# A change to a kernel

A Trainium2 kernel in raw Bass. Each change is traced through the code before it is run; then its result is given, and at the end why.

## The inputs

The reference program's inputs, by name, type and shape:

~~~text
L0_attn_x: float32 [4, 256, 512]
L0_attn_Wq: float32 [512, 512]
L0_attn_Wk: float32 [128, 512]
L0_attn_Wv: float32 [128, 512]
L0_attn_Wo: float32 [512, 512]
L0_ffn_W1: float32 [512, 2048]
L0_ffn_fc1_bias: float32 [2048]
L0_ffn_W2: float32 [2048, 512]
L0_ffn_fc2_bias: float32 [512]
L1_attn_w_qkv: float32 [768, 512]
L1_attn_b_qkv: float32 [768]
L1_attn_w_dense: float32 [512, 512]
L1_attn_b_dense: float32 [512]
L1_ffn_w12: float32 [1024, 512]
L1_ffn_b12: float32 [1024]
L1_ffn_w3: float32 [512, 512]
L1_ffn_b3: float32 [512]
~~~

## The kernel

This version passes the check below. Parts that the changes do not touch are left out, as marked.

~~~python
from contextlib import ExitStack
import numpy as np
import concourse.bass as bass
from concourse import mybir
F32 = mybir.dt.float32
F32R = mybir.dt.float32r
BF16 = mybir.dt.bfloat16
ALU = mybir.AluOpType
ACT = mybir.ActivationFunctionType
AX = mybir.AxisListType
P = 128
B, T, D = 4, 256, 512
HD = 16
NH, NKV = 32, 8
REP = NH // NKV
KT = D // P
QKV = (NH + 2 * NKV) * HD
S = 4
UH = NH // S
TT = T // P
NT = B * TT
HALF = B * T // 2
HT = HALF // P
ROWS = 96
MROW = 4 * HD
EPS = 1e-5
SCALES = (1.0 / 4.0, 1.0 / 16.0)
MASKED = -1e38
CHUNKS = (2048 // P, 512 // P)
ACC = (0, 1, 2, 6)
HID = (5, 4, 3, 7)
def attention_start(L):
    n0, u0 = B * L, B * S * L
    o = [("ln", n0), ("xn", n0, 0), ("xn", n0, 1), ("store_xn", n0)]
    for pair in (2, 0):
        o += [("qkv", n0, pair), ("store", n0, pair)]
    o += [("load_km", n0, 0), ("load_q", n0, 0), ("load_q", n0, 1),
          ("qkv", n0, 1), ("store", n0, 1), ("load_ke", n0, 0),
          ("stats", L, 1), ("ln", n0 + 1), ("stats", L, 2), ("v", n0), ("xn", n0 + 1, 0), ("xn", n0 + 1, 1), ("store_xn", n0 + 1),
          ("stats", L, 3), ("load_km", n0, 1), ("load_ke", n0, 1)]
    for pair, u in ((0, u0), (1, u0 + 1)):
        o += [("qkv", n0 + 1, pair), ("store", n0 + 1, pair)]
        o += [("m", u, i) for i in range(8)]
    k = o.index(("m", u0 + 1, 3))
    o = o[:k] + [("mt", u0), ("mrow", u0)] + o[k:] + [("load_q", n0, 2), ("load_q", n0, 3)]
    return [x for x in o if x[0] != "stats" or L == 0]
def attention_order(L):
    n0, u0, u1 = B * L, B * S * L, B * S * (L + 1)
    o = []
    for u in range(u0, u1):
        n, s = divmod(u, S)
        b = n - n0
        more = b < B - 1
        for i in range(8):
            if i == 0:
                if s == 0 and b > 0:
                    o += [("load_ke", n, 1), ("load_q", n, 3)]
                if s > 1 and more:
                    o += [("load_q", n + 1, s - 1)]
                if s == 2 and more:
                    o += [("load_km", n + 1, 1), ("load_ke", n + 1, 0)]
                if s > 0 and not more:
                    o += [("load_xf", L, s - 1)]
            o += [("st", u, i)]
            if u + 2 < u1:
                o += [("m", u + 2, i)]
            if i == 1 and u > u0:
                o += [("pv", u - 1, 1)]
            if i == 2 and s == 0 and b > 0:
                o += [("v", n)]
            if i == 2 and u + 1 < u1:
                o += [("mt", u + 1), ("mrow", u + 1)]
            if i == 3 and s == 1 and more:
                o += [("load_km", n + 1, 0), ("load_q", n + 1, 0)]
            if i in (2, 3, 4, 5) and u > u0:
                o += [("norm", u - 1, i - 2)]
            if i == 5:
                o += [("pv", u, 0)]
            if more and (s, i) == (0, 3):
                o += [("qkv", n + 1, 2), ("store", n + 1, 2)]
            if b > 0 and more and (s, i) == (0, 6):
                o += [("qkv", n + 1, 0), ("store", n + 1, 0)]
            if b > 0 and more and (s, i) == (2, 2):
                o += [("qkv", n + 1, 1), ("store", n + 1, 1)]
            if b > 0 and (s, i) in ((1, 1), (1, 4)):
                o += [("wo", n - 1, i // 4)]
            if b + 2 < B:
                if (s, i) == (2, 6):
                    o += [("ln", n + 2)]
                if (s, i) in ((3, 1), (3, 4)):
                    o += [("xn", n + 2, i // 4)]
                if (s, i) == (3, 4):
                    o += [("store_xn", n + 2)]
            if not more:
                for at, x in {(2, 3): ("up", 0), (2, 5): ("up", 1), (2, 7): ("down", 0)}.items():
                    if at == (s, i):
                        o += [("split", L) + x]
                if (s, i) == (3, 4):
                    o += [("up", L, 0)]
    o += [("load_xf", L, 3), ("pv", u1 - 1, 1)]
    o += [("norm", u1 - 1, k) for k in range(4)]
    last = [("hidden", L, 0), ("wo", n0 + B - 1, 0), ("wo", n0 + B - 1, 1)]
    return o + ([("up", L, 1)] + last if L == 0 else last + [("up", L, 1)])
def ffn_order(L):
    C = CHUNKS[L]
    o = []
    start = attention_start(1) if L == 0 else []
    for c in range(2 * C + 1):
        if c < 2 * C:
            if c > 1:
                o += [("up", L, c)]
            if c > 0:
                o += [("hidden", L, c)]
            if c + 2 < 2 * C:
                o += [("split", L, "up", c + 2)]
        late = [x for x in start if x[0] == "load_q" and x[2] > 1]
        if L == 0 and c >= 2 * C - 8:
            fills = [x for x in start if x not in late]
            k = c - (2 * C - 8)
            share = -(-len(fills) // 8)
            o += fills[share * k:share * k + share // 2]
        if c + 1 < 2 * C:
            o += [("split", L, "down", c + 1)]
        if c >= 1:
            if (c - 1) % C == 0:
                o += [("bias", L, (c - 1) // C)]
            o += [("down", L, c - 1)]
            if (c - 1) % C == C - 1:
                h = (c - 1) // C
                o += [("add", L, h)]
                o += [("stats", 1, h)] if L == 0 else [("out", h)]
        if L == 0 and c >= 2 * C - 8:
            o += fills[share * k + share // 2:share * k + share]
        if L == 0 and c == 2 * C - 1:
            o += late
        if L == 0 and 2 * C - 14 <= c < 2 * C - 10:
            o += [("split", 1, "attn", c - (2 * C - 14))]
    return o
def program_order():
    o = [("stats", 0, 0)]
    start = attention_start(0)
    k = start.index(("qkv", 0, 2))
    o += start[:k] + [("split", 0, "attn", 0), ("split", 0, "attn", 1)] + start[k:]
    k = o.index(("qkv", 1, 0))
    o = o[:k] + [("split", 0, "attn", 2), ("split", 0, "attn", 3)] + o[k:]
    for L in range(2):
        o += attention_order(L) + ffn_order(L)
    return o
def work_banks(order, wk):
    bank, before, last = {}, {}, {}
    beside, turn = False, 0
    for x in order:
        if x[0] == "mt" and x[1] % (B * S) == B * S - 1:
            beside = True
        if x == ("st", B * S, 0):
            beside = False
        if x in wk:
            if beside:
                k = 3 if x[0] == "mt" and x[1] % (B * S) == B * S - 1 else (3, 7)[turn % 2]
            else:
                k = 3 + turn % 3
            turn += 1
            bank[x], before[x] = k, last.get(k)
            last[k] = x
    return bank, before
def numbered(order, *kinds):
    return {x: k for k, x in enumerate(x for x in order if x[0] in kinds)}
def build(nc, x_in, attn_w, up_w, down_w, up_b, qkv_b, out_b, rope, out):
    order = program_order()
    wk = numbered(order, "m", "mt", "xn", "qkv", "v", "wo")
    cp = numbered(order, "xn", "qkv")
    sp = numbered(order, "split")
# ... lines 173 to 175 left out
    ups = numbered(order, "up")
    downs = numbered(order, "down")
    adds = numbered(order, "add")
    bank_of, before = work_banks(order, wk)
    units_done, hidden_done, count = {}, {}, {"pv": 0, "hidden": 0}
    for x in order:
        if x[0] == "hidden" or x[0] == "pv" and x[2] == 1:
            count[x[0]] += 1
        if x in wk:
            units_done[x], hidden_done[x] = count["pv"], count["hidden"]
    hips = {x: k for k, x in enumerate(x for x in order if x[0] == "qkv" and x[1] >= B)}
    qscr = nc.dram_tensor("q_parts", (2 * B, S, 2 * HD, UH * T), F32, kind="Internal").ap()
    kscr = nc.dram_tensor("k_parts", (2 * B, 4, HD, NKV * T), F32, kind="Internal").ap()
    xscr = nc.dram_tensor("xn_parts", (2, 2, P, 2 * KT, HALF), F32, kind="Internal").ap()
    with ExitStack() as ctx:
        def sb(name, shape, dt=F32):
            return ctx.enter_context(nc.sbuf_tensor(name, shape, dt))
        def sem(name):
            return ctx.enter_context(nc.semaphore(name))
        banks = ctx.enter_context(nc.psum_tensor("banks", [P, 8, 512], F32))
        x_res = sb("x_res", [P, NT, D])
        w_qkv = sb("w_qkv", [P, 2, KT, QKV], F32R)
        w_out = sb("w_out", [P, 2, S, D], F32R)
        raw = sb("raw", [P, 2, 1536])
        w_up = sb("w_up", [P, 2, 2, 1024], F32R)
        w_down = sb("w_down", [P, 2, 2, 512], F32R)
        xn = sb("xn", [P, TT, D])
        xnT = sb("xnT", [P, 2, KT, T], F32R)
# ... lines 204 to 247 left out
        raw_loaded = [sem(f"raw_loaded{k}") for k in range(2)]
        hi_split = sem("hi_split")
        lo_split = sem("lo_split")
# ... lines 251 to 254 left out
        wk_filled = sem("wk_filled")
        wk_copied = sem("wk_copied")
        wk_emptied = sem("wk_emptied")
# ... lines 258 to 266 left out
        o_turned = sem("o_turned")
# ... lines 268 to 271 left out
        ctx_lo = sem("ctx_lo")
# ... lines 273 to 277 left out
        xf_loaded = [sem(f"xf_loaded{k}") for k in range(2)]
        up_done = sem("up_done")
# ... lines 280 to 282 left out
        lo_done = sem("lo_done")
        bias_added = sem("bias_added")
        down_done = sem("down_done")
        added = sem("added")
        out_done = sem("out_done")
        def st_index(u, i):
            return 8 * u + i
        def unit(u):
            n, s = divmod(u, S)
            return n, s, s // 2
        def stores_in(layers, slot):
            return sum(k % 2 == slot for x, k in stg.items() if x[1] < B * layers)
        def work_bank(x):
            return bank_of[x]
        def last_fill(x, b):
            return [y for y in order[:order.index(x)] if bank_of.get(y) == b][-1]
        def stat_tiles(x):
            _, L, h = x
            w = TT if L == 0 else HT
            return range(w * h, w * h + w)
# ... lines 303 to 315 left out
        def wait_weights_free(eng, L, what, k):
            if what == "attn" and L == 1:
                eng.wait_ge(wk_filled, wk[("wo", B - 1, 1)] + 1)
            if what == "up" and L == 1 and k < 2:
                eng.wait_ge(down_done, 2 * CHUNKS[0])
            if what == "up" and ups[("up", L, k)] >= 2:
                eng.wait_ge(up_done, ups[("up", L, k)] - 1)
            if what == "down" and downs[("down", L, k)] >= 2:
                eng.wait_ge(down_done, downs[("down", L, k)] - 1)
        IDENT, ZEROED, ONES_V, M_ROWS, ALL_MADE = 2, 3, 5, 6, 13
        block = ctx.enter_context(nc.Block())
        @block.sync
        def _(sp_):
            for b in range(B):
                sp_.dma_start(x_res[:, TT * b:TT * b + TT, :],
                              x_in[b].rearrange("(t p) d -> p t d", p=P)).then_inc(x_loaded[b], 16)
            for dst, src in ((table[:, :, :], rope), (bias_qkv[:, :], qkv_b), (bias_up[:, :], up_b)):
                sp_.dma_start(dst, src).then_inc(c_loaded, 16)
            sp_.wait_ge(made, ZEROED)
            for row in (0, 32):
                sp_.dma_start(bias_raw[row:row + 2, :, :], out_b).then_inc(c_loaded, 16)
            for x in order:
                if x[0] == "store_xn":
                    n = x[1]
                    L, b = divmod(n, B)
                    sp_.wait_ge(wk_emptied, wk[("xn", n, 1)] + 1)
                    if n >= 1:
                        sp_.wait_ge(xn_stored, 16 * n)
                    sp_.dma_start(xscr[L, b // 2, :, :, (b % 2) * T:(b % 2) * T + T],
                                  xnT[:, :, :, :].rearrange("p h k t -> p (h k) t").bitcast(F32)).then_inc(xn_stored, 16)
                if x[0] == "store":
                    _, n, pair = x
                    k = stg[x]
                    if n < B:
                        sp_.wait_ge(wk_emptied, wk[("qkv", n, pair)] + 1)
                    else:
                        sp_.wait_ge(rot_lo, hips[("qkv", n, pair)] + 1)
                    if pair < 2:
                        for j in range(2):
                            dst = qscr[n, 2 * pair + j].rearrange("(h d) (g t) -> (d g) h t", h=2, g=UH)
                            sp_.dma_start(dst, stage[:, k % 2, :, j, :].bitcast(F32)).then_inc(staged[k % 2], 16)
                    else:
                        for j in range(2):
                            dst = kscr[n].rearrange("(h e) d (g t) -> e (d g) h t", e=2, g=NKV)[j]
                            sp_.dma_start(dst, stage[:, k % 2, :, 0, :].bitcast(F32)).then_inc(staged[k % 2], 16)
                if x[0] == "load_q":
                    _, n, s = x
                    k = stg[("store", n, s // 2)]
                    sp_.wait_ge(staged[k % 2], 32 * (k // 2 + 1))
                    if n % B:
                        sp_.wait_ge(st_filled, st_index(S * (n - 1) + s, 7) + 1)
                    elif n:
                        sp_.wait_ge(up_done, ups[("up", 0, (s // 2 + 1) * CHUNKS[0] - 1)] + 1)
                    for e in range(2):
                        sp_.dma_start(big[32 * e:32 * e + 32, s, :, :].rearrange("p g t -> p (g t)").bitcast(F32),
                                      qscr[n, s]).then_inc(q_loaded[s], 16)
                if x[0] in ("load_km", "load_ke"):
                    kind, n, f = x
                    k = stg[("store", n, 2)]
                    sp_.wait_ge(staged[k % 2], 32 * (k // 2 + 1))
                    g = slice(4 * f * T, (4 * f + 4) * T)
                    buf, done = (k_max, km_loaded[f]) if kind == "load_km" else (k_exp, ke_loaded[f])
                    if n and kind == "load_km":
                        sp_.wait_ge(wk_filled, wk[("m", S * (n - 1) + 2 * f + 1, 7)] + 1)
                    elif n:
                        sp_.wait_ge(st_filled, st_index(S * (n - 1) + 2 * f + 1, 7) + 1)
                    sp_.dma_start(buf[0:4 * HD, 4 * f:4 * f + 4, :].rearrange("p g t -> p (g t)").bitcast(F32),
                                  kscr[n].rearrange("q d x -> (q d) x")[:, g]).then_inc(done, 16)
                if x[0] == "mrow":
                    u = x[1]
                    n, s, f = unit(u)
                    sp_.wait_ge(wk_emptied, wk[("mt", u)] + 1)
                    sp_.dma_start(big[MROW:MROW + 1, s, :, :].bitcast(F32),
                                  max_t[:, u % 2, :].bitcast(F32)).then_inc(m_loaded[s], 16)
                if x[0] == "load_xf":
                    _, L, e = x
                    h, part = divmod(e, 2)
                    sp_.wait_ge(xn_stored, 16 * B * (L + 1))
                    sp_.wait_ge(st_filled, st_index(S * (B * L + B - 1) + e, 7) + 1)
                    for rows in (slice(0, 64), slice(64, P)):
                        sp_.dma_start(big[rows, e, :, :].rearrange("p g t -> p (g t)").bitcast(F32),
                                      xscr[L, h, rows, part * KT:part * KT + KT].rearrange("p k t -> p (k t)")
                                      ).then_inc(xf_loaded[h], 16)
                if x[0] == "out":
                    h = x[1]
                    for t in range(HT):
                        tile = HT * h + t
                        sp_.wait_ge(added, 4 * adds[("add", 1, h)] + t + 1)
                        sp_.dma_start(out[tile // TT, (tile % TT) * P:(tile % TT) * P + P, :],
                                      x_res[:, tile, :]).then_inc(out_done, 16)
            sp_.wait_ge(out_done, 16 * NT)
        @block.gpsimd
        def _(pool):
            def load(k, x):
                src, n, _ = piece(*x[1:])
                pool.dma_start(raw[:, k % 2, 0:n], src).then_inc(raw_loaded[k % 2], 16)
            pieces = [x for x in order if x[0] == "split"]
            load(0, pieces[0])
# ... lines 414 to 444 left out
            def in_order():
                pool.wait_ge(*last[0])
            for x in order:
                if x[0] == "split" and sp[x] + 2 < len(pieces):
                    pool.wait_ge(lo_split, sp[x] + 1)
                    load(sp[x] + 2, pieces[sp[x] + 2])
                if x[0] == "norm" and x[2] == 3:
# ... lines 452 to 455 left out
                    nc.gpsimd.tensor_tensor(ctxT[:, 1, s, :], o_t[:, :], ctxT[:, 0, s, :].bitcast(F32),
                                            ALU.subtract).then_inc(ctx_lo, 1)
                    last[0] = (ctx_lo, u + 1)
                if x[0] == "qkv" and x[1] >= B:
# ... lines 460 to 475 left out
        def _(pe):
            def work(x):
                k, y = bank_of[x], before[x]
                if y:
                    pe.wait_ge(wk_emptied, wk[y] + 1)
                if k == 7 and (not y or units_done[x] > units_done[y]):
                    pe.wait_ge(o_turned, units_done[x])
                if k in (4, 5) and y and hidden_done[x] > hidden_done[y]:
                    pe.wait_ge(lo_done, hidden_done[x])
                return k
            def three(out_ap, lhs, rhs, first, last, **kw):
                for j, (a, b_) in enumerate(((0, 0), (1, 0), (0, 1))):
                    mm = nc.tensor.matmul(out_ap, lhs(a), rhs(b_), start=first and j == 0, stop=last and j == 2, **kw)
                return mm
            pe.wait_ge(made, IDENT)
            for x in order:
                if x[0] == "xn":
                    _, n, t = x
                    k = work(x)
                    pe.wait_ge(ln_done, TT * n + t + 1)
                    for c in range(KT):
                        mm = nc.tensor.transpose(banks[:, k, c * P:c * P + P], xn[:, t, c * P:c * P + P], ident[:, :])
                    mm.then_inc(wk_filled, 1)
                if x[0] == "qkv":
                    _, n, pair = x
                    k = work(x)
                    pe.wait_ge(wk_emptied, wk[("xn", n, 1)] + 1)
                    pe.wait_ge(lo_split, sp[("split", n // B, "attn", 1)] + 1)
                    for j in range(2):
                        m = (2 * pair + j) * P
                        for c in range(KT):
                            mm = three(banks[:, k, j * T:j * T + T],
                                       lambda h: w_qkv[:, h, c, m:m + P], lambda h: xnT[:, h, c, :],
                                       c == 0, c == KT - 1)
                    mm.then_inc(wk_filled, 1)
                if x[0] == "v":
                    n = x[1]
                    k = work(x)
                    pe.wait_ge(wk_copied, cp[("qkv", n, 2)] + 1)
                    for t in range(TT):
                        mm = nc.tensor.transpose(banks[:, k, t * P:t * P + P], v_t[:, t * P:t * P + P], ident[:, :])
                    mm.then_inc(wk_filled, 1)
                if x[0] == "m":
                    _, u, i = x
# ... lines 520 to 533 left out
                    if n >= B:
                        diagonal = banks[:, k, :].rearrange("p (r t) -> p r t", r=2)[:, :, t * P:t * P + P]
                        mm = nc.tensor.matmul(diagonal, identb[:, :], mask_qk[:, None, :].to_broadcast([P, 2, P]),
                                              start=False, stop=True, skip_group_check=True)
                    mm.then_inc(wk_filled, 1)
                if x[0] == "mt":
                    u = x[1]
                    n, s, f = unit(u)
                    k = work(x)
                    pe.wait_ge(wk_emptied, wk[("m", u, 7)] + 1)
                    for t in range(TT):
                        mm = nc.tensor.transpose(banks[0:UH, k, t * P:t * P + P], neg_max[:, s, t, :], ident[:, :])
                    mm.then_inc(wk_filled, 1)
                if x[0] == "st":
                    _, u, i = x
# ... lines 549 to 564 left out
                    else:
# ... lines 566 to 569 left out
                        mm = nc.tensor.matmul(part[:, :, 0:P], identb[:, :], mask_kq[:, None, :].to_broadcast([P, 2, P]),
                                              start=False, stop=True, skip_group_check=True)
                    mm.then_inc(st_filled, 1)
                if x[0] == "pv":
                    _, u, t = x
                    n, s, f = unit(u)
                    pe.wait_ge(exp_done, st_index(u, 4 * t + 3) + 1)
                    if t == 0 and u >= 2:
                        pe.wait_ge(o_turned, u - 1)
                    if x == ("pv", B * S, 0):
                        pe.wait_ge(added, NT)
                    if x == ("pv", B * S + 1, 0):
                        pe.wait_ge(wk_emptied, wk[last_fill(x, 7)] + 1)
                    if t == 0 and s == 0:
                        pe.wait_ge(wk_emptied, wk[("v", n)] + 1)
                    for g in range(4):
                        o = banks[32 * g:32 * g + 32, 6 + u % 2, :]
# ... lines 587 to 589 left out
                            p_ = p_[:, 0:2 * P].rearrange("p (r t) -> p r t", r=2)
                        mm = nc.tensor.matmul(o, v_sb[:, t, 4 * f + g, :], p_, start=t == 0, stop=t == 1,
                                              skip_group_check=True)
                    mm.then_inc(pv_done, 1)
                if x[0] == "wo":
                    _, n, t = x
                    k = work(x)
                    pe.wait_ge(ctx_lo, S * (n + 1))
                    pe.wait_ge(lo_split, sp[("split", n // B, "attn", 3)] + 1)
                    for s in range(S):
                        mm = three(banks[:, k, :], lambda h: ctxT[:, h, s, t * P:t * P + P],
                                   lambda h: w_out[:, h, s, :], s == 0, s == S - 1)
                    mm.then_inc(wk_filled, 1)
                if x[0] == "up":
                    _, L, c = x
                    h = c // CHUNKS[L]
                    pe.wait_ge(lo_split, sp[("split", L, "up", c)] + 1)
                    if c % CHUNKS[L] == 0:
                        pe.wait_ge(xf_loaded[h], 64 * (L + 1))
                    hid_banks = [HID[c % 2]] if L == 0 else [HID[2 * (c % 2)], HID[2 * (c % 2) + 1]]
                    if c < 2:
                        for k in hid_banks:
                            pe.wait_ge(wk_emptied, wk[last_fill(x, k)] + 1)
                        if 7 in hid_banks:
                            pe.wait_ge(o_turned, B * S * (L + 1))
                    else:
                        pe.wait_ge(lo_done, ups[x] - 1)
                    xf = big[:, 2 * h:2 * h + 2, :, :].rearrange("p a g t -> p (a g t)").rearrange(
                        "p (h k t) -> p h k t", h=2, k=KT)
                    for j, k in enumerate(hid_banks):
                        for q in range(KT):
                            mm = three(banks[:, k, :],
                                       lambda e: w_up[:, c % 2, e, (j * KT + q) * P:(j * KT + q) * P + P],
                                       lambda e: xf[:, e, q, :], q == 0, q == KT - 1)
                    mm.then_inc(up_done, 1)
                if x[0] == "bias":
                    _, L, h = x
                    if h == 0:
                        pe.wait_ge(exp_done, 8 * B * S * (L + 1))
                        pe.wait_ge(o_turned, B * S * (L + 1))
                    else:
                        pe.wait_ge(added, 4 * (2 * L + h))
                    pe.wait_ge(bias_split, 1)
                    for t in range(HT):
                        nc.tensor.matmul(banks[:, ACC[t], :], ones[:, :], bias_out[:, L, :],
                                         start=True, stop=False, skip_group_check=True)
                if x[0] == "down":
                    _, L, c = x
                    pe.wait_ge(lo_split, sp[("split", L, "down", c)] + 1)
                    pe.wait_ge(lo_done, downs[x] + 1)
                    for t in range(HT):
                        mm = three(banks[:, ACC[t], :], lambda h: hid_part[L][h][:, c % 2, t * P:t * P + P],
                                   lambda h: w_down[:, c % 2, h, :], False, c % CHUNKS[L] == CHUNKS[L] - 1,
                                   skip_group_check=True)
                    mm.then_inc(down_done, 1)
        @block.scalar
        def _(act):
            copies = 0
            for x in order:
                if x[0] == "split":
                    k = sp[x]
                    _, n, parts = piece(*x[1:])
                    act.wait_ge(raw_loaded[k % 2], 16 * (k // 2 + 1))
                    wait_weights_free(act, *x[1:])
                    nc.scalar.copy(parts[0], raw[:, k % 2, 0:n]).then_inc(hi_split, 1)
                if x[0] == "stats":
                    k = stt[x]
# ... lines 657 to 660 left out
                if x[0] == "xn":
                    _, n, t = x
                    act.wait_ge(wk_filled, wk[x] + 1)
                    if n and t == 0:
                        act.wait_ge(wk_filled, max(wk[("qkv", n - 1, j)] for j in range(3)) + 1)
                        act.wait_ge(xn_stored, 16 * n)
                    nc.scalar.copy(xnT[:, 0, :, t * P:t * P + P],
                                   banks[:, work_bank(x), :].rearrange("p (k t) -> p k t", k=KT)).then_inc(wk_copied, 1)
                if x[0] == "qkv":
                    _, n, pair = x
                    k = stg[("store", n, pair)]
                    w = 2 if pair < 2 else 1
                    bank = banks[:, work_bank(x), :].rearrange("p (j t) -> p j t", j=2)
                    act.wait_ge(wk_filled, wk[x] + 1)
                    if n < B:
                        if k >= 2:
                            act.wait_ge(staged[k % 2], 32 * (k // 2))
                        ins = nc.scalar.copy(stage[:, k % 2, 0, 0:w, :], bank[:, 0:w, :])
                    else:
                        if hips[x]:
                            act.wait_ge(rot_cos, hips[x])
                            act.wait_ge(wk_emptied, wk[next(y for y, k_ in hips.items() if k_ == hips[x] - 1)] + 1)
                        for j in range(w):
                            ins = nc.scalar.activation(qkv_v[:, j, :], bank[:, j, :], ACT.Identity,
                                                       bias=bias_qkv[:, 2 * pair + j:2 * pair + j + 1])
                    if pair == 2:
                        if n % B:
                            act.wait_ge(wk_filled, wk[("v", n - 1)] + 1)
                        elif n:
                            act.wait_ge(wk_filled, wk[("v", n - 1)] + 1)
                        if n < B:
                            ins = nc.scalar.copy(v_t[:, :], bank[:, 1, :])
# ... lines 693 to 699 left out
                if x[0] == "st":
# ... lines 701 to 707 left out
                    if x == ("st", B * S, 0):
                        act.wait_ge(lo_done, 2 * CHUNKS[0])
                    if u:
                        act.wait_ge(pv_done, 2 * (u - 1) + t + 1)
# ... lines 712 to 714 left out
                if x[0] == "norm" and x[2] == 3:
# ... lines 716 to 718 left out
                    if n and s == 0:
                        act.wait_ge(wk_filled, wk[("wo", n - 1, 1)] + 1)
                    nc.scalar.copy(ctxT[:, 0, s, :], o_t[:, :]).then_inc(ctx_hi, 1)
                if x[0] == "hidden":
                    _, L, c = x
                    k = ups[("up", L, c)]
                    hid_hi = hid_part[L][0]
                    act.wait_ge(up_done, k + 1)
                    act.wait_ge(c_loaded, 80)
                    cc = c % CHUNKS[L]
# ... lines 729 to 733 left out
                    if L == 0:
                        bias = bias_up[:, cc:cc + 1]
                        if k >= 2:
                            act.wait_ge(down_done, k - 1)
                            act.wait_ge(lo_done, k - 1)
                        nc.scalar.activation(hid_hi[:, c % 2, :], banks[:, HID[c % 2], :], ACT.Gelu_apprx_tanh,
                                             bias=bias).then_inc(hi_done, 1)
                        nc.scalar.activation(hid_f[:, c % 2, :], banks[:, HID[c % 2], :], ACT.Gelu_apprx_tanh,
                                             bias=bias).then_inc(full_done, 1)
                    else:
                        act.wait_ge(lo_done, k - 1)
# ... lines 745 to 752 left out
            def link(ins):
                steps[0] += 1
                ins.then_inc(stat_steps, 1)
                dve.wait_ge(stat_steps, steps[0])
# ... lines 757 to 905 left out
_PERM_HEAD = [[4 * (4 * (s // 2) + g) + 2 * (s % 2) + r for g in range(4) for r in range(2)] for s in range(S)]
def _layouts(i):
    def q_rows(head_row):
        return np.array([head_row(_PERM_HEAD[s][h]) + d for s in range(S) for d in range(HD) for h in range(UH)])
    def kd(base):
        return np.array([base(g) + d for d in range(HD) for g in range(NKV)])
    def gd(base):
        return np.array([base(g) + d for g in range(NKV) for d in range(HD)])
    def by_part(w):
        return w.T.reshape(KT, P, -1).transpose(1, 0, 2)
# ... lines 916 to 923 left out
    attn = [np.concatenate([by_part(w).reshape(P, -1), o.reshape(P, -1)], 1) for w, o in zip((w0, w1), outs)]
# ... lines 925 to 940 left out
def kernel(**inputs):
    import concourse.bacc as _bacc
    from concourse.bass_utils import run_bass_kernel_spmd as _run
    nc = _bacc.Bacc("TRN2", target_bir_lowering=False, num_devices=1)
    arrays = _layouts({k: np.asarray(v) for k, v in inputs.items()})
    a = {k: nc.dram_tensor(f"in_{k}", v.shape, F32, kind="ExternalInput").ap() for k, v in arrays.items()}
    out = nc.dram_tensor("out", (B, T, D), F32, kind="ExternalOutput").ap()
    build(nc, a["x"], [a["attn0"], a["attn1"]], [a["up0"], a["up1"]], [a["down0"], a["down1"]],
          a["up_b"], a["qkv_b"], a["out_b"], a["rope"], out)
    r = _run(nc, [{f"in_{k}": v for k, v in arrays.items()}], core_ids=[0])
    return r.results[0]["out"]
~~~

## The check

Each version is built for the chip and then run in the instruction-level simulator with its race detector on. The run must end, and the outputs must be finite and agree with the reference within bounds. A version can fail by a data race, a semaphore race, a deadlock, NaN or inf, wrong values, a read of memory that it has not written, or a refusal by the build. The simulator fills memory that was never written with NaN and refuses most reads of bytes that still belong to an earlier tile. The race detector takes semaphore waits and drains, with what follows from them, as order. Queue order serves between TensorE's matmuls and transposes, except in the row-tile case below; on another engine it does not order a compute instruction's write after an earlier compute instruction's read, whatever the distance. It also counts as data races, when nothing orders them, two engines on one PSUM bank and 32-partition quadrant, reads included; two matmuls from different row tiles of one tiling mode into one bank and quadrant; and two Pool instructions in which different Q7 cores both read or both write the same 16 partitions, the cores being counted from each operand's start partition. A wait on an engine's compute instruction covers its earlier compute instructions. Most reads of SBUF or PSUM bytes last written under another tensor's name are refused, padding included.

## Change 1, to the kernel above

~~~diff
--- before.py
+++ after.py
@@ -28,22 +28,72 @@
 MASKED = -1e38
 CHUNKS = (2048 // P, 512 // P)
 ACC = (0, 1, 2, 6)
+BESIDE = 9
 HID = (5, 4, 3, 7)
+def parts(x):
+    count = KT * (x[1] + 1) if x[0] == "up" else 4
+    return [("part", x, p) for p in range(count - 1)] + [x]
+def woven(main, side, ahead=0):
+    o, done = [], 0
+    for k, x in enumerate(main):
+        o.append(x)
+        want = len(side) * max(k + 1 - ahead, 0) // (len(main) - ahead)
+        o += side[done:want]
+        done = want
+    return o
 def attention_start(L):
     n0, u0 = B * L, B * S * L
     o = [("ln", n0), ("xn", n0, 0), ("xn", n0, 1), ("store_xn", n0)]
     for pair in (2, 0):
-        o += [("qkv", n0, pair), ("store", n0, pair)]
+        o += parts(("qkv", n0, pair)) + [("store", n0, pair)]
     o += [("load_km", n0, 0), ("load_q", n0, 0), ("load_q", n0, 1),
-          ("qkv", n0, 1), ("store", n0, 1), ("load_ke", n0, 0),
-          ("stats", L, 1), ("ln", n0 + 1), ("stats", L, 2), ("v", n0), ("xn", n0 + 1, 0), ("xn", n0 + 1, 1), ("store_xn", n0 + 1),
-          ("stats", L, 3), ("load_km", n0, 1), ("load_ke", n0, 1)]
+          ("stats", L, 1), ("ln", n0 + 1)] + parts(("qkv", n0, 1)) + [("store", n0, 1), ("load_ke", n0, 0),
+          ("xn", n0 + 1, 0), ("xn", n0 + 1, 1), ("store_xn", n0 + 1), ("stats", L, 2), ("v", n0)]
     for pair, u in ((0, u0), (1, u0 + 1)):
-        o += [("qkv", n0 + 1, pair), ("store", n0 + 1, pair)]
-        o += [("m", u, i) for i in range(8)]
-    k = o.index(("m", u0 + 1, 3))
+        proj = parts(("qkv", n0 + 1, pair)) + [("store", n0 + 1, pair)]
+        ms = [("m", u, i) for i in range(8)]
+        o += woven(ms, proj) if L == 0 else proj + ms
+        if pair == 0:
+            o += [("stats", L, 3), ("load_km", n0, 1), ("load_ke", n0, 1)]
+    k = o.index(("m", u0 + 1, 2))
     o = o[:k] + [("mt", u0), ("mrow", u0)] + o[k:] + [("load_q", n0, 2), ("load_q", n0, 3)]
     return [x for x in o if x[0] != "stats" or L == 0]
+def beside_units(n, L):
+    b = n - B * L
+    more = b < B - 1
+    at = {(s, i): [] for s in range(S) for i in range(8)}
+    def place(s, i, steps):
+        for k, x in enumerate(steps):
+            place_at = (s + (i + k) // 8, (i + k) % 8)
+            at[place_at].append(x)
+        return place_at
+    def project(s, i, pair):
+        end = place(s, i, parts(("qkv", n + 1, pair)))
+        at[end].append(("store", n + 1, pair))
+    if b > 0:
+        place(0, 2, [("v", n)])
+    if more:
+        project(0, 2, 2)
+        if b > 0:
+            place(0, 0, parts(("qkv", n + 1, 0))[2:])
+            at[0, 1].append(("store", n + 1, 0))
+            project(2, 2, 1)
+    if b > 0:
+        place(0, 6, parts(("wo", n - 1, 0)))
+        place(1, 1, parts(("wo", n - 1, 1)))
+    if b + 2 < B:
+        at[2, 6].append(("ln", n + 2))
+        at[3, 1].append(("xn", n + 2, 0))
+        at[3, 4] += [("xn", n + 2, 1), ("store_xn", n + 2)]
+        place(3, 6, parts(("qkv", n + 2, 0))[:2])
+    if not more:
+        at[2, 3].append(("split", L, "up", 0))
+        at[2, 5].append(("split", L, "up", 1))
+        at[2, 7].append(("split", L, "down", 0))
+        place(3, 0, parts(("up", L, 0)))
+        if L == 0:
+            place(3, 4, parts(("up", L, 1)))
+    return at
 def attention_order(L):
     n0, u0, u1 = B * L, B * S * L, B * S * (L + 1)
     o = []
@@ -51,6 +101,8 @@
         n, s = divmod(u, S)
         b = n - n0
         more = b < B - 1
+        if s == 0:
+            beside = beside_units(n, L)
         for i in range(8):
             if i == 0:
                 if s == 0 and b > 0:
@@ -66,8 +118,6 @@
                 o += [("m", u + 2, i)]
             if i == 1 and u > u0:
                 o += [("pv", u - 1, 1)]
-            if i == 2 and s == 0 and b > 0:
-                o += [("v", n)]
             if i == 2 and u + 1 < u1:
                 o += [("mt", u + 1), ("mrow", u + 1)]
             if i == 3 and s == 1 and more:
@@ -76,92 +126,76 @@
                 o += [("norm", u - 1, i - 2)]
             if i == 5:
                 o += [("pv", u, 0)]
-            if more and (s, i) == (0, 3):
-                o += [("qkv", n + 1, 2), ("store", n + 1, 2)]
-            if b > 0 and more and (s, i) == (0, 6):
-                o += [("qkv", n + 1, 0), ("store", n + 1, 0)]
-            if b > 0 and more and (s, i) == (2, 2):
-                o += [("qkv", n + 1, 1), ("store", n + 1, 1)]
-            if b > 0 and (s, i) in ((1, 1), (1, 4)):
-                o += [("wo", n - 1, i // 4)]
-            if b + 2 < B:
-                if (s, i) == (2, 6):
-                    o += [("ln", n + 2)]
-                if (s, i) in ((3, 1), (3, 4)):
-                    o += [("xn", n + 2, i // 4)]
-                if (s, i) == (3, 4):
-                    o += [("store_xn", n + 2)]
-            if not more:
-                for at, x in {(2, 3): ("up", 0), (2, 5): ("up", 1), (2, 7): ("down", 0)}.items():
-                    if at == (s, i):
-                        o += [("split", L) + x]
-                if (s, i) == (3, 4):
-                    o += [("up", L, 0)]
+            o += beside[s, i]
     o += [("load_xf", L, 3), ("pv", u1 - 1, 1)]
     o += [("norm", u1 - 1, k) for k in range(4)]
-    last = [("hidden", L, 0), ("wo", n0 + B - 1, 0), ("wo", n0 + B - 1, 1)]
-    return o + ([("up", L, 1)] + last if L == 0 else last + [("up", L, 1)])
+    o += [("hidden", L, 0), ("wo", n0 + B - 1, 0), ("wo", n0 + B - 1, 1)]
+    return o + ([("up", L, 1)] if L == 1 else [])
 def ffn_order(L):
     C = CHUNKS[L]
-    o = []
-    start = attention_start(1) if L == 0 else []
+    first = 2 * C - BESIDE
+    cut = L == 0
+    o, late = [], []
     for c in range(2 * C + 1):
+        part = []
+        cut = L == 0 and c >= first
         if c < 2 * C:
             if c > 1:
-                o += [("up", L, c)]
+                part += parts(("up", L, c)) if cut else [("up", L, c)]
             if c > 0:
-                o += [("hidden", L, c)]
+                part += [("hidden", L, c)]
             if c + 2 < 2 * C:
-                o += [("split", L, "up", c + 2)]
-        late = [x for x in start if x[0] == "load_q" and x[2] > 1]
-        if L == 0 and c >= 2 * C - 8:
-            fills = [x for x in start if x not in late]
-            k = c - (2 * C - 8)
-            share = -(-len(fills) // 8)
-            o += fills[share * k:share * k + share // 2]
-        if c + 1 < 2 * C:
-            o += [("split", L, "down", c + 1)]
+                part += [("split", L, "up", c + 2)]
         if c >= 1:
             if (c - 1) % C == 0:
-                o += [("bias", L, (c - 1) // C)]
-            o += [("down", L, c - 1)]
+                part += [("bias", L, (c - 1) // C)]
+            part += parts(("down", L, c - 1)) if cut else [("down", L, c - 1)]
             if (c - 1) % C == C - 1:
                 h = (c - 1) // C
-                o += [("add", L, h)]
-                o += [("stats", 1, h)] if L == 0 else [("out", h)]
-        if L == 0 and c >= 2 * C - 8:
-            o += fills[share * k + share // 2:share * k + share]
-        if L == 0 and c == 2 * C - 1:
-            o += late
-        if L == 0 and 2 * C - 14 <= c < 2 * C - 10:
-            o += [("split", 1, "attn", c - (2 * C - 14))]
+                part += [("add", L, h)]
+                part += [("stats", 1, h)] if L == 0 else [("out", h)]
+        if c + 1 < 2 * C:
+            part += [("split", L, "down", c + 1)]
+        if L == 0 and first - 6 <= c < first - 2:
+            part += [("split", 1, "attn", c - (first - 6))]
+        if cut:
+            late += part
+        else:
+            o += part
+    if L == 0:
+        start = attention_start(1)
+        tail = [x for x in start if x[0] == "load_q" and x[2] > 1]
+        o += woven(late, [x for x in start if x not in tail]) + tail
     return o
 def program_order():
     o = [("stats", 0, 0)]
     start = attention_start(0)
-    k = start.index(("qkv", 0, 2))
+    k = start.index(("part", ("qkv", 0, 2), 0))
     o += start[:k] + [("split", 0, "attn", 0), ("split", 0, "attn", 1)] + start[k:]
-    k = o.index(("qkv", 1, 0))
+    k = o.index(("m", 0, 0))
     o = o[:k] + [("split", 0, "attn", 2), ("split", 0, "attn", 3)] + o[k:]
     for L in range(2):
         o += attention_order(L) + ffn_order(L)
     return o
 def work_banks(order, wk):
-    bank, before, last = {}, {}, {}
-    beside, turn = False, 0
-    for x in order:
-        if x[0] == "mt" and x[1] % (B * S) == B * S - 1:
+    bank, before, last, taken = {}, {}, {}, set()
+    beside, recent = False, [3, 4, 5, 7]
+    for step in order:
+        x = step[1] if step[0] == "part" else step
+        if step[0] == "mt" and step[1] % (B * S) == B * S - 1:
             beside = True
-        if x == ("st", B * S, 0):
+        if step == ("st", B * S, 0):
             beside = False
-        if x in wk:
-            if beside:
-                k = 3 if x[0] == "mt" and x[1] % (B * S) == B * S - 1 else (3, 7)[turn % 2]
-            else:
-                k = 3 + turn % 3
-            turn += 1
+        if x in wk and x not in bank:
+            choice = (3, 4, 5) if not beside else (3,) if x[0] == "mt" and x[1] % (B * S) == B * S - 1 else (3, 7)
+            k = [k for k in recent if k in choice and k not in taken][0]
+            recent.remove(k)
+            recent.append(k)
             bank[x], before[x] = k, last.get(k)
             last[k] = x
+            taken.add(k)
+        if step in wk:
+            taken.remove(bank[step])
     return bank, before
 def numbered(order, *kinds):
     return {x: k for k, x in enumerate(x for x in order if x[0] in kinds)}
@@ -181,8 +215,10 @@
     for x in order:
         if x[0] == "hidden" or x[0] == "pv" and x[2] == 1:
             count[x[0]] += 1
-        if x in wk:
-            units_done[x], hidden_done[x] = count["pv"], count["hidden"]
+        y = x[1] if x[0] == "part" else x
+        if y in wk and y not in units_done:
+            units_done[y], hidden_done[y] = count["pv"], count["hidden"]
+    in_parts = {x for x in order if x[0] == "part"}
     hips = {x: k for k, x in enumerate(x for x in order if x[0] == "qkv" and x[1] >= B)}
     qscr = nc.dram_tensor("q_parts", (2 * B, S, 2 * HD, UH * T), F32, kind="Internal").ap()
     kscr = nc.dram_tensor("k_parts", (2 * B, 4, HD, NKV * T), F32, kind="Internal").ap()
@@ -327,6 +363,8 @@
         @block.sync
         def _(sp_):
             for b in range(B):
+                if b == 2:
+                    sp_.wait_ge(raw_loaded[1], 16)
                 sp_.dma_start(x_res[:, TT * b:TT * b + TT, :],
                               x_in[b].rearrange("(t p) d -> p t d", p=P)).then_inc(x_loaded[b], 16)
             for dst, src in ((table[:, :, :], rope), (bias_qkv[:, :], qkv_b), (bias_up[:, :], up_b)):
@@ -488,7 +526,15 @@
                     mm = nc.tensor.matmul(out_ap, lhs(a), rhs(b_), start=first and j == 0, stop=last and j == 2, **kw)
                 return mm
             pe.wait_ge(made, IDENT)
-            for x in order:
+            for step in order:
+                x = step[1] if step[0] == "part" else step
+                count = len(parts(x)) if x[0] in ("qkv", "wo", "up", "down") else 1
+                cut = ("part", x, 0) in in_parts
+                part = step[2] if step[0] == "part" else count - 1 if cut else None
+                opens, closes = part in (0, None), part in (count - 1, None)
+                def mine(groups):
+                    w = len(groups) // count
+                    return groups if part is None else groups[part * w:part * w + w]
                 if x[0] == "xn":
                     _, n, t = x
                     k = work(x)
@@ -498,16 +544,17 @@
                     mm.then_inc(wk_filled, 1)
                 if x[0] == "qkv":
                     _, n, pair = x
-                    k = work(x)
-                    pe.wait_ge(wk_emptied, wk[("xn", n, 1)] + 1)
-                    pe.wait_ge(lo_split, sp[("split", n // B, "attn", 1)] + 1)
-                    for j in range(2):
+                    k = work(x) if opens else work_bank(x)
+                    if opens:
+                        pe.wait_ge(wk_emptied, wk[("xn", n, 1)] + 1)
+                        pe.wait_ge(lo_split, sp[("split", n // B, "attn", 1)] + 1)
+                    for j, c in mine([(j, c) for j in range(2) for c in range(KT)]):
                         m = (2 * pair + j) * P
-                        for c in range(KT):
-                            mm = three(banks[:, k, j * T:j * T + T],
-                                       lambda h: w_qkv[:, h, c, m:m + P], lambda h: xnT[:, h, c, :],
-                                       c == 0, c == KT - 1)
-                    mm.then_inc(wk_filled, 1)
+                        mm = three(banks[:, k, j * T:j * T + T],
+                                   lambda h: w_qkv[:, h, c, m:m + P], lambda h: xnT[:, h, c, :],
+                                   c == 0, c == KT - 1)
+                    if closes:
+                        mm.then_inc(wk_filled, 1)
                 if x[0] == "v":
                     n = x[1]
                     k = work(x)
@@ -593,35 +640,38 @@
                     mm.then_inc(pv_done, 1)
                 if x[0] == "wo":
                     _, n, t = x
-                    k = work(x)
-                    pe.wait_ge(ctx_lo, S * (n + 1))
-                    pe.wait_ge(lo_split, sp[("split", n // B, "attn", 3)] + 1)
-                    for s in range(S):
+                    k = work(x) if opens else work_bank(x)
+                    if opens:
+                        pe.wait_ge(ctx_lo, S * (n + 1))
+                        pe.wait_ge(lo_split, sp[("split", n // B, "attn", 3)] + 1)
+                    for s in mine(range(S)):
                         mm = three(banks[:, k, :], lambda h: ctxT[:, h, s, t * P:t * P + P],
                                    lambda h: w_out[:, h, s, :], s == 0, s == S - 1)
-                    mm.then_inc(wk_filled, 1)
+                    if closes:
+                        mm.then_inc(wk_filled, 1)
                 if x[0] == "up":
                     _, L, c = x
                     h = c // CHUNKS[L]
-                    pe.wait_ge(lo_split, sp[("split", L, "up", c)] + 1)
-                    if c % CHUNKS[L] == 0:
-                        pe.wait_ge(xf_loaded[h], 64 * (L + 1))
                     hid_banks = [HID[c % 2]] if L == 0 else [HID[2 * (c % 2)], HID[2 * (c % 2) + 1]]
-                    if c < 2:
-                        for k in hid_banks:
-                            pe.wait_ge(wk_emptied, wk[last_fill(x, k)] + 1)
-                        if 7 in hid_banks:
-                            pe.wait_ge(o_turned, B * S * (L + 1))
-                    else:
-                        pe.wait_ge(lo_done, ups[x] - 1)
+                    if opens:
+                        pe.wait_ge(lo_split, sp[("split", L, "up", c)] + 1)
+                        if c % CHUNKS[L] == 0:
+                            pe.wait_ge(xf_loaded[h], 64 * (L + 1))
+                        if c < 2:
+                            for k in hid_banks:
+                                pe.wait_ge(wk_emptied, wk[last_fill(x, k)] + 1)
+                            if 7 in hid_banks:
+                                pe.wait_ge(o_turned, B * S * (L + 1))
+                        else:
+                            pe.wait_ge(lo_done, ups[x] - 1)
                     xf = big[:, 2 * h:2 * h + 2, :, :].rearrange("p a g t -> p (a g t)").rearrange(
                         "p (h k t) -> p h k t", h=2, k=KT)
-                    for j, k in enumerate(hid_banks):
-                        for q in range(KT):
-                            mm = three(banks[:, k, :],
-                                       lambda e: w_up[:, c % 2, e, (j * KT + q) * P:(j * KT + q) * P + P],
-                                       lambda e: xf[:, e, q, :], q == 0, q == KT - 1)
-                    mm.then_inc(up_done, 1)
+                    for j, q in mine([(j, q) for j in range(L + 1) for q in range(KT)]):
+                        mm = three(banks[:, hid_banks[j], :],
+                                   lambda e: w_up[:, c % 2, e, (j * KT + q) * P:(j * KT + q) * P + P],
+                                   lambda e: xf[:, e, q, :], q == 0, q == KT - 1)
+                    if closes:
+                        mm.then_inc(up_done, 1)
                 if x[0] == "bias":
                     _, L, h = x
                     if h == 0:
@@ -635,13 +685,15 @@
                                          start=True, stop=False, skip_group_check=True)
                 if x[0] == "down":
                     _, L, c = x
-                    pe.wait_ge(lo_split, sp[("split", L, "down", c)] + 1)
-                    pe.wait_ge(lo_done, downs[x] + 1)
-                    for t in range(HT):
+                    if opens:
+                        pe.wait_ge(lo_split, sp[("split", L, "down", c)] + 1)
+                        pe.wait_ge(lo_done, downs[x] + 1)
+                    for t in mine(range(HT)):
                         mm = three(banks[:, ACC[t], :], lambda h: hid_part[L][h][:, c % 2, t * P:t * P + P],
                                    lambda h: w_down[:, c % 2, h, :], False, c % CHUNKS[L] == CHUNKS[L] - 1,
                                    skip_group_check=True)
-                    mm.then_inc(down_done, 1)
+                    if closes:
+                        mm.then_inc(down_done, 1)
         @block.scalar
         def _(act):
             copies = 0
~~~

### Trace

1. The hunks, in order.
- `parts` cuts a step into `("part", x, p)` entries plus `x` itself; `woven` merges two lists. `attention_start` moves `stats`, `v`, `qkv(n0,1)` and `mt`.
- `beside_units` replaces the fixed placements in `attention_order`, spreading qkv, wo and up over the i slots; L=0 `up 1` moves before the last norms.
- `ffn_order`: beside work starts at c=23, the last chunks are cut, `split down` comes after `down c-1`, and layer 1 attn splits fall at c=17..20.
- `work_banks`: least recently used choice among banks 3,4,5 or 3,7, with a `taken` set.
- `units_done`/`hidden_done` are recorded at the opening part.
- sync waits `raw_loaded[1] >= 16` before x load b=2.
- PE: qkv, wo, up and down run a share per part, wait at `opens`, increment at `closes`.

2. Shares on the PE. qkv has 8 groups over 4 parts, two (j,c) pairs each. wo has 4 over 4, down HT=4 over 4. up in L=0 has 4 over 4, in L=1 8 over 8. Every division is exact. A part step p takes groups p·w..p·w+w; the closing `x` takes part count-1, because `cut` finds part 0 in `in_parts`. An uncut step has part None, so it opens, runs everything and closes. The one list taken in slices is `parts(("qkv", n+2, 0))[:2]` at (3,6),(3,7), with `[2:]` at (0,0),(0,1) of the next n. The first needs b+2<B, the second b>0 and more: both give batches 2 and 3. Nothing is lost or doubled.

3. Does an interrupted accumulation group survive? The Trainium skill's PSUM page says a first matmul clears the written bits of its whole bank in its quadrants. For qkv, j=0 finishes all four c before j=1 starts, so clearing harms no open sum. Interleaved work must stay in another bank, which step 4 tests.

4. `work_banks`: can a bank be handed out while open, or the list come up empty? `taken.add(k)` is at the first part, removal at the closing step. Traced for b=1: qkv(2,0) closes at (0,1); v at (0,2); qkv(2,2) runs (0,2)..(0,5); wo(0,0) (0,6)..(1,1); wo(0,1) opens at (1,1) after wo(0,0) closes; qkv(2,1) runs (2,2)..(2,5); xn(3) sits at (3,1),(3,4); qkv(3,0) opens at (3,6). One cut step is open at a time, so two of three banks remain for m and mt. In the beside stretch, layer 1's `proj + ms` keeps qkv parts contiguous among work steps; only up and down fall between, in banks 4,5 and ACC (0,1,2,6). mt(15), which insists on bank 3, comes at (2,2) of the last batch, after wo(n-1,1) closed at (1,4). The list is never empty.

5. Refill order. `work` waits `wk_emptied >= wk[y]+1`, y being the previous holder, which closed earlier in the order. `wk` numbers closing steps and `wk_filled` rises only at `closes`, so counts match even when m steps close inside an open qkv. The consumers ignore "part" tuples in the printed engine code. The emptying code is left out.

6. Bank 7. After mt(15) takes 3, the next work is wo(3,0), which gets 7. Its y is None, so it waits `o_turned >= 16`, the pv count at opening. In layer 1, 32 > 16 repeats the wait with 32. pv(17,0) waits the last fill of bank 7. Closed.

7. Early up against banks 5 and 4. up(0,0) opens at (3,0), up(0,1) at (3,4), banks 5 and 4; each waits `wk[last_fill(x, k)] + 1`. From (2,2) the choices are 3 and 7, so no later fill enters 4 or 5. L=1 up 0 uses banks 5 and 4 over (3,0)..(3,7) the same way. Layer 1's first work in 4 or 5 sees `hidden_done` 32 and waits `lo_done` 32.
Is its input ready? `xf_loaded[0]` needs 64(L+1): load_xf 0 and 1 sit at (1,0),(2,0), waiting on st of s=0 and s=1. Splits up 0 and 1 sit at (2,3),(2,5), before the opens. No cycle.

8. xnT, a single buffer. xn(3) at (3,1) overwrites after ACT waits the largest `wk` among qkv(2,j), the last closing at (2,5). qkv(3,0) opens at (3,6) after waiting xn(3,1) emptied. In attention_start, xn(n0+1) follows all three qkv(n0,·).

9. wo and ctxT. wo(n-1,0) at (0,6) needs `ctx_lo >= S*n`; the last norm stands at (0,5). The next ctxT write, norm at (1,5), waits wo(n-1,1), closed at (1,4). Both are behind in the order.

10. Stores and loads. Pair 0 now stores at (0,1), pair 2 at (0,5), pair 1 at (2,5). load_q(n+1,0) and load_km are at (1,3), load_q(n+1,2) at (3,0): all later. `stg` is renumbered from the order, so stage slots and `staged` counts follow. v(n) at (0,2) precedes qkv(n+1,2)'s close, whose copy into v_t waits `wk[("v", n - 1)] + 1` in its own numbering.

11. ffn_order. At c=24: up 24 waits `lo_done >= 23` (hidden 22, earlier); hidden 24 waits `down_done >= 23` (down 22, in iteration 23); split up 26 waits up 24; split down 25 waits `down_done >= 24`, down 23, now just before it. The last iteration 32 holds down 31, add and stats(1,1). Start steps need ln(4) and ln(5), tiles 0 to 3, from stats(1,0) at c=16. attn splits at 17..20 precede c=23. load_q(4,0) waits up 15; slots 2 and 3 wait up 31 in the tail. mrow(16) is behind load_q(4,0) on the issuing queue, whose wait has passed. No wait points forward.

12. The sync wait. `raw_loaded[1] >= 16` is met only by piece 1; piece 3 adds to it after `lo_split` 2, which needs piece 1 already in. Could the pool's load of piece 1 depend on a later sync DMA? That load lies in the left-out lines 414 to 444, so this is not settled; no printed line suggests it. stats(0,2), reading x load 2, comes later than the first split pair.

13. Moved stats: stats(0,3) now follows the first m block, still before ln(2) at (2,6) of batch 0. Its ACT scratch is in left-out lines; the order among stats and ln(1) is unchanged.

14. Weighing: no fault was found. The riskiest access is a cut qkv or wo held open in a work bank while m fills others; `k not in taken` with the `wk_emptied` wait on `before[x]` closes it. What remains open is the unseen pool preamble and DVE code. The forecast is a pass.

Verdict before the run: it passes the check (chance of passing: 86 in 100).

### Result

The version passed the check.

## Why change 1 passed

A near version deadlocked:

~~~text
DeadlockException: Deadlock detected!
simulate(): machine quiescent with 40 timeline(s) still parked — deadlock:
  core 0 I-1575: parked on SemWait { wait: SyncWait { sync_type: semaphore, id: 135, ant_name: Some("exp_done"), wait_mode: sem_ge_imm, wait_value: Some(47), wait_reg: None }, receive_overhead_ns: 29 }
  core 0 I-175: parked on SemWait { wait: SyncWait { sync_type: semaphore, id: 118, ant_name: Some("wk_emptied"), wait_mode: sem_ge_imm, wait_value: Some(93), wait_reg: None }, receive_overhead_ns: 0 }
[cut]
~~~

From that version to this one:

~~~diff
--- before.py
+++ after.py
@@ -76,13 +76,15 @@
         project(0, 2, 2)
         if b > 0:
-            project(0, 6, 0)
+            place(0, 0, parts(("qkv", n + 1, 0))[2:])
+            at[0, 1].append(("store", n + 1, 0))
             project(2, 2, 1)
     if b > 0:
-        place(1, 2, parts(("wo", n - 1, 0)))
-        place(1, 6, parts(("wo", n - 1, 1)))
+        place(0, 6, parts(("wo", n - 1, 0)))
+        place(1, 1, parts(("wo", n - 1, 1)))
     if b + 2 < B:
         at[2, 6].append(("ln", n + 2))
         at[3, 1].append(("xn", n + 2, 0))
         at[3, 4] += [("xn", n + 2, 1), ("store_xn", n + 2)]
+        place(3, 6, parts(("qkv", n + 2, 0))[:2])
     if not more:
         at[2, 3].append(("split", L, "up", 0))
@@ -186,5 +188,6 @@
             beside = False
         if x in wk and x not in bank:
-            k = [k for k in recent if k in ((3, 7) if beside else (3, 4, 5)) and k not in taken][0]
+            choice = (3, 4, 5) if not beside else (3,) if x[0] == "mt" and x[1] % (B * S) == B * S - 1 else (3, 7)
+            k = [k for k in recent if k in choice and k not in taken][0]
             recent.remove(k)
             recent.append(k)
~~~

The easiest place to break is the wait ACT makes before it overwrites ctxT: `act.wait_ge(wk_filled, wk[("wo", n - 1, 1)] + 1)`, in the last norm of a batch's first unit, at slot (1,5). ACT works in order, so it issues no later exp until that wo closes. The closing part must therefore stand in PE order before any step that needs those exps. `place(1, 1, parts(("wo", n - 1, 1)))` puts its four parts at (1,1) to (1,4), and `place(0, 6, parts(("wo", n - 1, 0)))` closes the other half at (1,1).

In the near version `place(1, 6, parts(("wo", n - 1, 1)))` closed at (2,1). For n=1, ACT reaches the norm of unit 4 and waits for wo(0,1). The message shows a wait on `exp_done` for 47. By `st_index` that is the exp of st(5,6), at (1,6), which ACT reaches only after that norm. The parked instruction is likely a PE score matmul that stands ahead of the wo's closing part, at (2,1) or earlier: a printed pv wait for unit 5 would want 44 or 48, and the st waits are left out. The printed lines close the cycle without it: pv(5,1) also stands in (2,1) ahead of that closing part, and its wait for 48 needs exps that ACT issues only after the norm. PE then never closes the wo and ACT never passes the norm. The rule comes from the code and the message: a wait must not need a step that, in another engine's order, stands behind a step needing work queued after that wait. The parked `wk_emptied` wait is likely a consequence.

The trace in hindsight. The forecast was right. Step 9 decided it: "The next ctxT write, norm at (1,5), waits wo(n-1,1), closed at (1,4)" holds on recount, though it did not follow ACT's later exps back to the PE. Step 14 ranked the bank choice as riskiest; the near run points to wo placement instead. Steps 5, 12 and 13 rested partly on left-out lines: the emptying code, the pool's first loads and the stats scratch. The pass settles those doubts for the simulator, including the `raw_loaded[1]` wait on sync; chip not run.

To carry over. When matmul groups are cut and spread over later slots, check for each consumer wait on another in-order engine that the closing part precedes every producer step needing work queued behind that wait.
